# A change to a kernel

A Trainium2 kernel in raw Bass. Each change is traced through the code before it is run; then its result is given, and at the end why.

## The inputs

From the reference program:

~~~python
kernel_name = 'mk_early_fusion_d1_tok_img768_r4_1a9aac'
~~~

The reference program's inputs, by name, type and shape:

~~~text
x: float32 [2, 3, 64, 64]
txt: float32 [2, 128, 192]
L0_tok_W0: float32 [64, 48]
L0_tok_b0: float32 [64]
L0_tok_W1: float32 [64, 192]
L0_tok_b1: float32 [64]
L0_tok_W2: float32 [64, 768]
L0_tok_b2: float32 [64]
L0_tok_Wf: float32 [192, 192]
L0_tok_bf: float32 [192]
L0_tok_idx0: int32 [4096]
L0_tok_idx1: int32 [1024]
L0_tok_idx2: int32 [256]
L0_attn_w_qkv: float32 [192, 576]
L0_attn_b_qkv: float32 [576]
L0_attn_w_out: float32 [192, 192]
L0_attn_b_out: float32 [192]
L0_ffn_w_router: float32 [4, 192]
L0_ffn_gamma1: float32 [192]
L0_ffn_beta1: float32 [192]
L0_ffn_w1: float32 [1344, 192]
L0_ffn_b1: float32 [1344]
L0_ffn_w2: float32 [384, 960]
L0_ffn_b2: float32 [384]
~~~

## The kernel

This version passes the check below. Parts that the changes do not touch are left out, as marked.

~~~python
from contextlib import ExitStack
import numpy as np
import concourse.bass as bass
from concourse import mybir
F32 = mybir.dt.float32
F32R = mybir.dt.float32r
BF16 = mybir.dt.bfloat16
U32 = mybir.dt.uint32
ALU = mybir.AluOpType
ACT = mybir.ActivationFunctionType
AX_X = mybir.AxisListType.X
P = 128
B = 2
IMG = 64
CH = 3
GP = 16
EMBED = 64
D = 192
D2 = D - P
IMG_TOK = 256
TXT_TOK = 128
SEQ = IMG_TOK + TXT_TOK
TOK = B * SEQ
NT = TOK // P
TB = SEQ // P
H = 12
HD = D // H
SLOT = 64
PAIRS = H // 2
HEADS = B * H
GROUP = 3
GROUPS = HEADS // GROUP
AHEAD = 6
VW = HD + 1
MLP = 4 * D
MT = MLP // P
E = 4
CAP = SEQ // 2
BLOCKS = [0, 24, 48, 96, 192]
KC = MT + 2
def constants():
    def interp(n_in):
        pos = np.clip((np.arange(IMG_TOK) + 0.5) * (n_in / IMG_TOK) - 0.5, 0, n_in - 1)
        i0 = np.floor(pos).astype(int)
        i1 = np.minimum(i0 + 1, n_in - 1)
        w = pos - i0
        a = np.zeros((B, n_in, B, IMG_TOK), np.float32)
        for b in range(B):
            a[b, i0, b, np.arange(IMG_TOK)] += (1.0 - w).astype(np.float32)
            a[b, i1, b, np.arange(IMG_TOK)] += w.astype(np.float32)
        return a.reshape(B * n_in, B * IMG_TOK)
    wide = np.zeros((P, P + 512 + 16), np.float32)
    wide[:, :P] = np.eye(P)
    wide[:, P:P + 512] = interp(64)
    wide[:, P + 512 + 7] = 1.0
    small = np.zeros((32, 512 + E * P + B * (D + 1)), np.float32)
    small[:, :512] = interp(16)
    for e in range(E):
        small[[e, E + e, 2 * E + e], 512 + e * P:512 + (e + 1) * P] = 1.0
    for b in range(B):
        at = 512 + E * P + b * (D + 1)
        for e in range(E):
            small[b * E + e, at:at + BLOCKS[e + 1]] = 1.0
            small[b * E + e, at + D] = 1.0
    return wide, small
def ring_uses():
    uses = []
    for step in range(-AHEAD, HEADS + 1):
        head = step + AHEAD
        if head < HEADS:
            uses += [("S", head, qt) for qt in range(TB)]
        if 0 < head <= HEADS and head % GROUP == 0:
            uses.append(("M", head // GROUP - 1))
    return uses
def early_fusion(nc, rows0, rows1, rows2, idx0, idx1, idx2, w0, w1, w2, tok_bias, wf, bf, txt,
                 wqkv, wout, wr, gb, fc1, fc2, wide, small, out):
    uses = ring_uses()
    use_at = {u: n for n, u in enumerate(uses)}
    with ExitStack() as ctx:
        def sb(name, shape, dt=F32):
            return ctx.enter_context(nc.sbuf_tensor(name, shape, dt))
        def sem(name):
            return ctx.enter_context(nc.semaphore(name))
        psum = ctx.enter_context(nc.psum_tensor("psum", [P, 8, 512], F32))
        wide_sb = sb("wide_sb", [P, P + 512 + 16])
        small_sb = sb("small_sb", [32, 512 + E * P + B * (D + 1)])
        eye = wide_sb[:, 0:P]
        interp1 = wide_sb[:, P:P + 512]
        interp2 = small_sb[:, 0:512]
        eye_bf = sb("eye_bf", [P, P], BF16)
        pick_col = sb("pick_col", [P, 15], BF16)
        spread = sb("spread", [3 * E, E, P], BF16)
        masks = small_sb[0:B * E, 512 + E * P:].rearrange("p (b d) -> p b d", b=B)
        ix0 = sb("ix0", [P, 32], U32)
        ix1 = sb("ix1", [P, 8], U32)
        ix2 = sb("ix2", [P, 2], U32)
# ... lines 97 to 102 left out
        wqkv_a = sb("wqkv_a", [P, 3 * D])
        wqkv_b = sb("wqkv_b", [D2 + 1, 3 * D])
# ... lines 105 to 107 left out
        wr_b = sb("wr_b", [D2, E])
        gb_a = sb("gb_a", [P, 2])
        gb_b = sb("gb_b", [D2, 2])
        fc1_a = sb("fc1_a", [P, MLP + 3 * D])
        fc1_b = sb("fc1_b", [D2 + 1, MLP + 3 * D])
        fc2_in = sb("fc2_in", [P, KC, 2 * D])
        fc2_sb = fc2_in[:, :, 0:D]
        gat0 = sb("gat0", [P, 32, 6])
        gat1 = sb("gat1", [P, 8, 24])
        gat2 = sb("gat2", [P, 2, 96])
# ... lines 118 to 122 left out
        turned2 = sb("turned2", [96, 8, B, 16])
        level1 = sb("level1", [P, EMBED])
        level2 = sb("level2", [32, EMBED])
        levels = sb("levels", [EMBED, 3, 512])
        hid = sb("hid", [P, NT, D])
        xn = sb("xn", [P, NT, D])
        stats = sb("stats", [P, NT, 6])
# ... lines 130 to 132 left out
        half = sb("half", [P, NT])
# ... lines 134 to 136 left out
        nat_k = sb("nat_k", [P, 2, H, SLOT])
        q_t = sb("q_t", [P, PAIRS, TOK], F32R)
        k_t = sb("k_t", [P, PAIRS, TOK], F32R)
        v_sb = sb("v_sb", [P, NT, H, VW])
        neg_max = sb("neg_max", [P, 3, TB, GROUP])
        max_row = sb("max_row", [GROUP, 2, SEQ], F32R)
        prob = sb("prob", [P, 3, TB, SEQ])
        den = sb("den", [P, 2, GROUP * TB])
        att = sb("att", [P, NT, D])
        att_a = sb("att_a", [P, TOK])
        att_b = sb("att_b", [D2 + 1, TOK])
# ... lines 148 to 153 left out
        rest = sb("rest", [P, NT, 2, E])
        gate_rows = sb("gate_rows", [3 * E, NT, P], BF16)
        beats = sb("beats", [P, 4, SEQ], BF16)
        ones_row = sb("ones_row", [B * E, SEQ])
        rank = sb("rank", [B * E, SEQ])
        inside = sb("inside", [B * E, SEQ])
        last_rank = sb("last_rank", [B * E, 1])
        room = sb("room", [B * E, 1])
        at_edge = sb("at_edge", [B * E, SEQ])
        place = sb("place", [B * E, SEQ])
        chosen = sb("chosen", [B * E, SEQ])
        weight = sb("weight", [P, NT, E])
        weight_d = sb("weight_d", [P, NT, D])
        acc = sb("acc", [P, NT, D])
        gelu = sb("gelu", [P, MT, TOK])
        gate_all = gelu[:, 0:E, :].rearrange("p c (b n) -> p b c n", b=B)
        z = y0
        in_idx = sem("in_idx")
        in_tok = sem("in_tok")
        in_txt = sem("in_txt")
        in_qkv = sem("in_qkv")
        in_out = sem("in_out")
        in_fc1 = sem("in_fc1")
        in_fc2 = sem("in_fc2")
        got1 = sem("got1")
        got2 = sem("got2")
        got0 = sem("got0")
        consts_ready = sem("consts_ready")
        apart = sem("apart")
        pe_tok = sem("pe_tok")
        ev_tok = sem("ev_tok")
        ev_level = sem("ev_level")
        dve_done = sem("dve_done")
# ... lines 187 to 190 left out
        pe_turn = sem("pe_turn")
        turned = sem("turned")
        qkv_done = sem("qkv_done")
        high_ready = sem("high_ready")
        low_ready = sem("low_ready")
# ... lines 196 to 201 left out
        rows_in = [[sem(f"rows_in_{n}_{layer}") for n in range(GROUPS)] for layer in range(2)]
        s2_done = sem("s2_done")
        exp_ready = sem("exp_ready")
        av_done = sem("av_done")
        norm_ready = sem("norm_ready")
        proj_done = sem("proj_done")
        hid_ready = sem("hid_ready")
        logits_done = sem("logits_done")
# ... lines 210 to 229 left out
        def s1_count(layer, head, qt):
            return layer * HEADS * TB + head * TB + qt + 1
        @block.sync
        def _(sp):
            sp.dma_start(ix1[:], idx1).then_inc(in_idx, 16)
            sp.dma_start(ix2[:], idx2).then_inc(in_idx, 16)
            sp.dma_start(ix0[:], idx0).then_inc(in_idx, 16)
            for dst, src in ((wide_sb, wide), (small_sb, small), (w1_sb, w1), (w2_sb, w2), (w0_sb, w0),
                             (tok_bias_sb, tok_bias), (wf_sb, wf)):
                sp.dma_start(dst[:], src).then_inc(in_tok, 16)
            sp.dma_start(bf_sb[:], bf[0:1, :].to_broadcast([P, D])).then_inc(in_tok, 16)
            for b in range(B):
                sp.dma_start(hid[:, TB * b + TB - 1, :], txt[b]).then_inc(in_txt, 16)
            sp.dma_start(wqkv_a[:], wqkv[0:P]).then_inc(in_qkv, 16)
            sp.dma_start(wqkv_b[:], wqkv[P:]).then_inc(in_qkv, 16)
            sp.dma_start(wout_a[:], wout[0:P]).then_inc(in_out, 16)
            sp.dma_start(wout_b[:], wout[P:]).then_inc(in_out, 16)
            sp.dma_start(wr_a[:], wr[0:P]).then_inc(in_out, 16)
            sp.dma_start(wr_b[:], wr[P:]).then_inc(in_out, 16)
            sp.dma_start(gb_a[:], gb[0:P]).then_inc(in_out, 16)
            sp.dma_start(gb_b[:], gb[P:]).then_inc(in_out, 16)
            sp.dma_start(fc1_a[:], fc1[0:P]).then_inc(in_fc1, 16)
            sp.dma_start(fc1_b[:], fc1[P:]).then_inc(in_fc1, 16)
            sp.dma_start(fc2_in[:, 0:KC - 1, :], fc2[0:(KC - 1) * P].rearrange("(c p) d -> p c d", p=P)).then_inc(in_fc2, 16)
            sp.dma_start(fc2_in[0:D2 + 1, KC - 1, :], fc2[(KC - 1) * P:]).then_inc(in_fc2, 16)
            for layer in range(2):
                for g in range(GROUPS):
                    sp.wait_ge(rows_ready, layer * GROUPS + g + 1)
                    for n in range(GROUP):
                        b, h = divmod(g * GROUP + n, H)
                        at = SLOT * (h % 2) + 3 * HD
                        sp.dma_start(q_t[at:at + 1, h // 2, b * SEQ:(b + 1) * SEQ].bitcast(F32),
                                     max_row[n:n + 1, g % 2, :].bitcast(F32)).then_inc(rows_in[layer][g], 16)
            for t in range(NT):
                b, p = divmod(t, TB)
                sp.wait_ge(z_ready, t + 1)
                sp.dma_start(out[b, p * P:(p + 1) * P, :], z[:, t, :]).then_inc(stored, 16)
            sp.wait_ge(stored, 16 * NT)
        @block.gpsimd
        def _(pool):
            pool.wait_ge(in_idx, 48)
            def gather(dst, rows, index, done):
                nc.gpsimd.indirect_dma_start(
                    out=dst, out_offset=None, in_=rows,
                    in_offset=bass.IndirectOffsetOnAxis(ap=index, axis=0)).then_inc(done, 16)
            for j in range(8):
                gather(gat1[:, j, :], rows1, ix1[:, j:j + 1], got1)
            for j in range(2):
                gather(gat2[:, j, :], rows2, ix2[:, j:j + 1], got2)
            for j in range(32):
                gather(gat0[:, j, :], rows0, ix0[:, j:j + 1], got0)
            pool.wait_ge(consts_ready, 1)
            for n in range(3):
                pool.wait_ge(mv_ready, n + 1)
                pool.tensor_tensor(rstd[:], var_eps[:], half[:], ALU.pow).then_inc(rstd_ready, 1)
        @block.tensor
        def _(pe):
            mm = nc.tensor.matmul
            pe.wait_ge(in_tok, 128)
# ... lines 289 to 324 left out
            def turn(src, t, bank, done):
                nc.tensor.transpose(psum[:, bank, 0:P], src[:, t, 0:P], eye)
                nc.tensor.transpose(psum[0:D2, bank, P:2 * P], src[:, t, P:D], eye).then_inc(done, 1)
            def project(layer, weights, at):
                wa, wb = weights
                def stacks(t):
                    pe.wait_ge(high_ready, 2 * (layer * NT + t + 1))
                    pe.wait_ge(low_ready, layer * NT + t + 1)
                    for u in range(3):
                        n = 3 * (layer * NT + t) + u
                        if n >= 2:
                            pe.wait_ge(stack_ready, n - 1)
                        for i in range(4):
                            c = 4 * u + i
                            nat = (nat_q, nat_k)[c // PAIRS]
                            pair = c % PAIRS
                            last = nc.tensor.transpose(
                                psum[:, 6 + n % 2, i * P:(i + 1) * P],
                                nat[:, t % 2, 2 * pair:2 * pair + 2, :], eye)
                        last.then_inc(stack_psum, 1)
                for t in range(NT):
                    if layer == 0:
                        pe.wait_ge(xn_ready, t + 1)
                        if t >= 2:
                            pe.wait_ge(turned, t - 1)
                        turn(xn, t, 4 + t % 2, pe_turn)
                        pe.wait_ge(turned, t + 1)
                    else:
                        pe.wait_ge(hin_ready, t // TB + 1)
                    if t >= 2:
                        pe.wait_ge(high_ready, 2 * (layer * NT + t - 1))
                        pe.wait_ge(low_ready, layer * NT + t - 1)
                    tok = slice(t * P, (t + 1) * P)
                    for bank, w in ((2 * (t % 2), slice(at, at + 2 * D)),
                                    (2 * (t % 2) + 1, slice(at + 2 * D, at + 3 * D))):
                        n = w.stop - w.start
                        mm(psum[:, bank, 0:n], x_a[:, tok], wa[:, w], start=True, stop=False)
                        last = mm(psum[:, bank, 0:n], x_b[:, tok], wb[:, w], start=False, stop=True)
                    last.then_inc(qkv_done, 1)
                    if t >= 1:
                        stacks(t - 1)
                stacks(NT - 1)
            def attention(layer):
                def free_ring_bank(n):
                    if n < 2:
                        return
                    if uses[n - 2][0] == "S":
                        pe.wait_ge(max_ready, s1_count(layer, uses[n - 2][1], uses[n - 2][2]))
                    else:
                        pe.wait_ge(rows_ready, layer * GROUPS + uses[n - 2][1] + 1)
                def scores_for_max(head):
                    b, h = divmod(head, H)
                    rows = slice(SLOT * (h % 2), SLOT * (h % 2) + 3 * HD)
                    for qt in range(TB):
                        n = use_at[("S", head, qt)]
                        free_ring_bank(n)
                        mm(psum[:, n % 2, 0:SEQ], q_t[rows, h // 2, b * SEQ + qt * P:b * SEQ + (qt + 1) * P],
                           k_t[rows, h // 2, b * SEQ:(b + 1) * SEQ], start=True, stop=True).then_inc(s1_done, 1)
                def turn_maxima(g):
                    n = use_at[("M", g)]
                    free_ring_bank(n)
                    pe.wait_ge(max_ready, s1_count(layer, g * GROUP + GROUP - 1, TB - 1))
                    for qt in range(TB):
                        last = nc.tensor.transpose(psum[0:GROUP, n % 2, qt * P:(qt + 1) * P],
                                                   neg_max[:, g % 3, qt, :], eye)
                    last.then_inc(rows_psum, 1)
                def scores_for_exp(head):
                    b, h = divmod(head, H)
                    rows = slice(SLOT * (h % 2), SLOT * (h % 2) + 3 * HD + 1)
                    if head % GROUP == 0:
                        pe.wait_ge(rows_in[layer][head // GROUP], 16 * GROUP)
                    for kt in range(TB):
                        n = layer * HEADS * TB + head * TB + kt
                        if n >= 4:
                            pe.wait_ge(exp_ready, n - 3)
                        mm(psum[:, 2 + n % 4, 0:SEQ], k_t[rows, h // 2, b * SEQ + kt * P:b * SEQ + (kt + 1) * P],
                           q_t[rows, h // 2, b * SEQ:(b + 1) * SEQ], start=True, stop=True).then_inc(s2_done, 1)
                def weigh_values(head):
                    b, h = divmod(head, H)
                    g, hl = divmod(head, GROUP)
                    if hl == 0 and g >= 2:
                        pe.wait_ge(norm_ready, layer * GROUPS + g - 1)
                    pe.wait_ge(exp_ready, s1_count(layer, head, TB - 1))
                    for qt in range(TB):
                        at = (hl * TB + qt) * VW
                        for kt in range(TB):
                            last = mm(psum[:, 6 + g % 2, at:at + VW], prob[:, head % 3, kt, qt * P:(qt + 1) * P],
                                      v_sb[:, TB * b + kt, h, :], start=kt == 0, stop=kt == TB - 1)
                    last.then_inc(av_done, 1)
                pe.wait_ge(stack_ready, 3 * NT * (layer + 1))
                for step in range(-AHEAD, HEADS + 1):
                    if 0 <= step < HEADS:
                        scores_for_exp(step)
                    head = step + AHEAD
                    if head < HEADS:
                        scores_for_max(head)
                    if 0 < head <= HEADS and head % GROUP == 0:
                        turn_maxima(head // GROUP - 1)
                    if step >= 1:
                        weigh_values(step - 1)
            pe.wait_ge(in_qkv, 32)
            project(0, (wqkv_a, wqkv_b), 0)
            attention(0)
            pe.wait_ge(in_out, 96)
            for t in range(NT):
                pe.wait_ge(norm_ready, GROUPS // B * (t // TB + 1))
                if t >= 2:
                    pe.wait_ge(turned, NT + t - 1)
                turn(att, t, t % 2, pe_turn)
                pe.wait_ge(turned, NT + t + 1)
                if t >= 2:
                    pe.wait_ge(hid_ready, t - 1)
                tok = slice(t * P, (t + 1) * P)
                mm(psum[:, 2 + t % 2, 0:D], att_a[:, tok], wout_a[:], start=True, stop=False)
                mm(psum[:, 2 + t % 2, 0:D], att_b[:, tok], wout_b[:], start=False, stop=True).then_inc(proj_done, 1)
            for t in range(NT):
                pe.wait_ge(xn_ready, NT + t + 1)
# ... lines 442 to 482 left out
            last.then_inc(chosen_psum, 1)
            pe.wait_ge(in_fc1, 32)
            for n in range(B * MT):
                b, f = divmod(n, MT)
# ... lines 487 to 490 left out
                mm(psum[:, 4 + n % 2, 0:SEQ], fc1_a[:, f * P:(f + 1) * P], x_a[:, tok], start=True, stop=False)
                mm(psum[:, 4 + n % 2, 0:SEQ], fc1_b[:, f * P:(f + 1) * P], x_b[:, tok],
                   start=False, stop=True).then_inc(fc1_done, 1)
            project(1, (fc1_a, fc1_b), MLP)
            attention(1)
            for t in range(NT):
                pe.wait_ge(norm_ready, GROUPS + GROUPS // B * (t // TB + 1))
                if t >= 2:
                    pe.wait_ge(turned, 4 * NT + t - 1)
                turn(att, t, t % 2, pe_turn)
                if t == 0:
                    pe.wait_ge(gelu_ready, B * MT)
                if t >= 2:
                    pe.wait_ge(z_ready, t - 1)
# ... lines 505 to 509 left out
                mm(psum[:, 2 + t % 2, 0:D], att_b[:, tok], fc2_sb[0:D2 + 1, MT + 1, :],
                   start=False, stop=True).then_inc(fc2_done, 1)
        @block.scalar
        def _(act):
# ... lines 514 to 522 left out
            def copy_turned(n, bank, dst_a, dst_b):
                t = n % NT
                tok = slice(t * P, (t + 1) * P)
                act.wait_ge(pe_turn, n + 1)
                act.activation(dst_a[:, tok], psum[:, bank, 0:P], ACT.Copy)
                act.activation(dst_b[0:D2, tok], psum[0:D2, bank, P:2 * P], ACT.Copy).then_inc(turned, 1)
# ... lines 529 to 540 left out
            def project(layer):
                for t in range(NT):
                    if layer == 0:
                        copy_turned(t, 4 + t % 2, x_a, x_b)
                    act.wait_ge(qkv_done, layer * NT + t + 1)
                    if t == 0:
                        act.wait_ge(consts_ready, 1)
                    if layer * NT + t >= 2:
                        act.wait_ge(stack_psum, 3 * (layer * NT + t - 1))
                    src = psum[:, 2 * (t % 2), 0:2 * D].rearrange("p (s h d) -> p s h d", s=2, h=H)
                    for s, nat, slots in ((0, nat_q, (0, 2)), (1, nat_k, (0, 1))):
                        dst = nat[:, t % 2].bitcast(F32R)
                        for n, slot in enumerate(slots):
                            last = act.activation(dst[:, :, slot * HD:(slot + 1) * HD], src[:, s], ACT.Copy)
                        last.then_inc(high_ready, 1)
                    if t >= 1:
                        stacks(layer, t - 1)
                stacks(layer, NT - 1)
            def attention(layer):
                for step in range(-AHEAD, HEADS + 1):
                    if 0 <= step < HEADS:
                        for kt in range(TB):
                            n = layer * HEADS * TB + step * TB + kt
                            act.wait_ge(s2_done, n + 1)
                            if layer * HEADS + step >= 3:
                                act.wait_ge(av_done, layer * HEADS + step - 2)
                            act.activation(prob[:, step % 3, kt, :], psum[:, 2 + n % 4, 0:SEQ], ACT.Exp,
                                           scale=float(HD) ** -0.5).then_inc(exp_ready, 1)
                    head = step + AHEAD
                    if 0 < head <= HEADS and head % GROUP == 0:
                        g = head // GROUP - 1
                        act.wait_ge(rows_psum, layer * GROUPS + g + 1)
                        if g >= 2:
                            act.wait_ge(rows_in[layer][g - 2], 16 * GROUP)
                        elif layer:
                            act.wait_ge(rows_in[0][GROUPS - 2 + g], 16 * GROUP)
                        act.activation(max_row[:, g % 2, :], psum[0:GROUP, use_at[("M", g)] % 2, 0:SEQ],
                                       ACT.Copy).then_inc(rows_ready, 1)
            project(0)
            attention(0)
            for t in range(NT):
                copy_turned(NT + t, t % 2, att_a, att_b)
            for t in range(NT):
                copy_turned(2 * NT + t, 4 + t % 2, xf_a, xf_b)
            act.wait_ge(logits_in, 1)
            act.activation(gate[:], gate[:], ACT.Exp).then_inc(exp4_ready, 1)
            for t in range(NT):
                tok = slice(t * P, (t + 1) * P)
                act.wait_ge(pe_turn, 3 * NT + t + 1)
                act.activation(x_a[:, tok], psum[:, 4 + t % 2, 0:P], ACT.Identity, scale=gb_a[:, 0:1], bias=gb_a[:, 1:2])
                act.activation(x_b[0:D2, tok], psum[0:D2, 4 + t % 2, P:2 * P], ACT.Identity,
# ... lines 592 to 595 left out
            for b in range(B):
                for e in range(E):
                    n = b * E + e
                    act.wait_ge(spread_done, n + 1)
                    act.activation(gate_all[:, b, e, :], psum[:, n % 4, 0:SEQ], ACT.Copy).then_inc(gate_all_ready, 1)
            for n in range(B * MT):
                b, f = divmod(n, MT)
                act.wait_ge(fc1_done, n + 1)
                act.activation(gelu[:, f, b * SEQ:(b + 1) * SEQ], psum[:, 4 + n % 2, 0:SEQ], ACT.Gelu).then_inc(gelu_ready, 1)
            project(1)
            attention(1)
            for t in range(NT):
                copy_turned(4 * NT + t, t % 2, att_a, att_b)
        @block.vector
        def _(dve):
            chain = [0]
            def link(instruction):
                chain[0] += 1
                instruction.then_inc(dve_done, 1)
                dve.wait_ge(dve_done, chain[0])
            dve.memset(half[:], -0.5)
            dve.memset(x_b[D2:D2 + 1, :], 1.0)
            dve.memset(att_b[D2:D2 + 1, :], 1.0)
            dve.memset(v_sb[:], 1.0)
            dve.memset(ones_row[:], 1.0)
            dve.memset(nat_q[:], 0.0)
            dve.memset(nat_k[:], 1.0).then_inc(consts_ready, 1)
            dve.wait_ge(in_tok, 128)
# ... lines 624 to 634 left out
            dve.wait_ge(pe_tok, 3)
            dve.tensor_copy(level1[:], psum[:, 2, 0:EMBED]).then_inc(ev_tok, 1)
            dve.wait_ge(pe_tok, 4)
            dve.tensor_copy(level2[:], psum[0:32, 3, 0:EMBED]).then_inc(ev_tok, 1)
            dve.wait_ge(got0, 32 * 16)
            for gt in range(2):
                last = dve.tensor_copy(own0[:, gt], gat0[:, GP * gt:GP * (gt + 1), :].rearrange("p j (b c) -> p b j c", b=B))
            last.then_inc(apart, 1)
# ... lines 643 to 647 left out
            dve.wait_ge(in_txt, 32)
            def layer_norm(n, src, dst, eps, ready):
                for t in range(NT):
                    last = dve.bn_stats(stats[:, t, :], src[:, t, :])
                link(last)
                for t in range(NT):
                    last = dve.bn_aggr(mv[:, t, :], stats[:, t, :])
                link(last)
                dve.tensor_scalar(var_eps[:], mv[:, :, 1], eps, None, ALU.add).then_inc(mv_ready, 1)
                dve.wait_ge(rstd_ready, n + 1)
                for t in range(NT):
                    dve.tensor_scalar(dst[:, t, :], src[:, t, :], mv[:, t, 0:1], rstd[:, t:t + 1],
                                      ALU.subtract, ALU.mult).then_inc(ready, 1)
            def project(layer):
                for t in range(NT):
                    dve.wait_ge(high_ready, 2 * (layer * NT + t + 1))
                    bank = psum[:, 2 * (t % 2), 0:2 * D].rearrange("p (s h d) -> p s h d", s=2, h=H)
                    dve.tensor_tensor(nat_q[:, t % 2, :, HD:2 * HD].bitcast(F32R), bank[:, 0], nat_q[:, t % 2, :, 0:HD], ALU.subtract)
                    dve.tensor_tensor(nat_k[:, t % 2, :, 2 * HD:3 * HD].bitcast(F32R), bank[:, 1], nat_k[:, t % 2, :, 0:HD], ALU.subtract)
                    dve.tensor_copy(v_sb[:, t, :, 0:HD], psum[:, 2 * (t % 2) + 1, 0:D].rearrange("p (h d) -> p h d", h=H))\
                       .then_inc(low_ready, 1)
            def attention(layer):
                def normalise(g):
                    b, h0 = divmod(g * GROUP, H)
                    dve.wait_ge(av_done, layer * HEADS + (g + 1) * GROUP)
                    o = psum[:, 6 + g % 2, 0:GROUP * TB * VW].rearrange("p (n d) -> p n d", d=VW)
                    link(dve.reciprocal(den[:, g % 2, :], o[:, :, HD]))
                    dst = att[:, TB * b:TB * (b + 1), h0 * HD:(h0 + GROUP) * HD].rearrange("p q (h d) -> p h q d", h=GROUP)
                    dve.tensor_tensor(dst, o[:, :, 0:HD].rearrange("p (h q) d -> p h q d", h=GROUP),
                                      den[:, g % 2, :].rearrange("p (h q o) -> p h q o", h=GROUP, o=1).to_broadcast([P, GROUP, TB, HD]),
                                      ALU.mult).then_inc(norm_ready, 1)
                for step in range(-AHEAD, HEADS + 1):
                    head = step + AHEAD
                    if head < HEADS:
                        g, hl = divmod(head, GROUP)
                        for qt in range(TB):
                            dve.wait_ge(s1_done, s1_count(layer, head, qt))
                            if hl == 0 and qt == 0 and g >= 3:
                                dve.wait_ge(rows_psum, layer * GROUPS + g - 2)
                            dve.tensor_reduce(neg_max[:, g % 3, qt, hl:hl + 1], psum[:, use_at[("S", head, qt)] % 2, 0:SEQ],
                                              AX_X, ALU.max, negate=True).then_inc(max_ready, 1)
                    if step >= 1 and step % GROUP == 0:
                        normalise(step // GROUP - 1)
            layer_norm(0, hid, xn, 1e-5, xn_ready)
            project(0)
# ... lines 693 to 723 left out
                dve.tensor_scalar(beats[:, n % 4, :], gate_all[:, b, e, :], gate[:, TB * b + mt, e:e + 1], None,
                                  ALU.is_lt).then_inc(beats_ready, 1)
            dve.wait_ge(counted, B * E * TB)
            link(dve.tensor_copy(rank[:], psum[0:B * E, 6, 0:SEQ]))
            link(dve.tensor_scalar(inside[:], rank[:], float(CAP), None, ALU.is_lt))
            link(dve.tensor_tensor(place[:], rank[:], inside[:], ALU.mult))
            link(dve.tensor_reduce(last_rank[:], place[:], AX_X, ALU.max))
# ... lines 731 to 737 left out
            for b in range(B):
                tok = slice(b * SEQ, (b + 1) * SEQ)
                dve.wait_ge(coef_psum, b + 1)
                dve.tensor_tensor(x_a[:, tok], x_a[:, tok], psum[:, b, 0:SEQ], ALU.mult)
                dve.tensor_tensor(x_b[:, tok], x_b[:, tok], psum[0:D2 + 1, 2 + b, 0:SEQ], ALU.mult).then_inc(hin_ready, 1)
            dve.wait_ge(chosen_psum, 1)
            for b in range(B):
# ... lines 745 to 750 left out
                n = BLOCKS[e + 1] - BLOCKS[e]
                dve.tensor_copy(weight_d[:, :, BLOCKS[e]:BLOCKS[e + 1]],
                                weight[:, :, e:e + 1].to_broadcast([P, NT, n]))
            dve.wait_ge(in_fc2, 32)
            dve.tensor_tensor(fc2_sb[:, 0:KC - 1, :], fc2_in[:, 0:KC - 1, 0:D], fc2_in[:, 0:KC - 1, D:2 * D], ALU.add)
            link(dve.tensor_tensor(fc2_sb[0:D2 + 1, KC - 1, :], fc2_in[0:D2 + 1, KC - 1, 0:D],
                                   fc2_in[0:D2 + 1, KC - 1, D:2 * D], ALU.add))
            project(1)
            attention(1)
            for t in range(NT):
                dve.wait_ge(fc2_done, t + 1)
                link(dve.tensor_tensor(z[:, t, :], psum[:, 2 + t % 2, 0:D], weight_d[:, t, :], ALU.mult))
                dve.tensor_tensor(z[:, t, :], z[:, t, :], acc[:, t, :], ALU.add).then_inc(z_ready, 1)
def kernel(x, txt, L0_tok_W0, L0_tok_b0, L0_tok_W1, L0_tok_b1, L0_tok_W2, L0_tok_b2, L0_tok_Wf, L0_tok_bf,
           L0_tok_idx0, L0_tok_idx1, L0_tok_idx2, L0_attn_w_qkv, L0_attn_b_qkv, L0_attn_w_out, L0_attn_b_out,
# ... lines 766 to 770 left out
    def patches(p):
        h = IMG // p
        t = x.reshape(B, CH, h, p, h, p).transpose(2, 4, 0, 3, 5, 1)
        return t.reshape(h * h, B * p * p * CH)
    def index(name, shape, order):
        i = a[name].view(np.uint32)
        return i.reshape(shape).transpose(order)
    wide, small = constants()
# ... lines 779 to 801 left out
    args = [nc.dram_tensor(k, v.shape, mybir.dt.from_np(v.dtype), kind="ExternalInput").ap() for k, v in arrays.items()]
    out = nc.dram_tensor("out", (B, SEQ, D), F32, kind="ExternalOutput").ap()
# ... lines 804 to 807 left out
~~~

## The check

Each version is built for the chip and then run in the instruction-level simulator with its race detector on. The run must end, and the outputs must be finite and agree with the reference within bounds. A version can fail by a data race, a semaphore race, a deadlock, NaN or inf, wrong values, a read of memory that it has not written, or a refusal by the build. The simulator fills memory that was never written with NaN and refuses most reads of bytes that still belong to an earlier tile.

## Change 1, to the kernel above

~~~diff
--- before.py
+++ after.py
@@ -30,14 +30,18 @@
 HEADS = B * H
 GROUP = 3
 GROUPS = HEADS // GROUP
+POOL_LOW = (0, 1)
 AHEAD = 6
-VW = HD + 1
+GW = GROUP * HD
+VN = GW + GROUP
+VW = 2 * GW + GROUP
 MLP = 4 * D
 MT = MLP // P
 E = 4
 CAP = SEQ // 2
 BLOCKS = [0, 24, 48, 96, 192]
 KC = MT + 2
+MERGE = 512 + E * P + B * (D + 1)
 def constants():
     def interp(n_in):
         pos = np.clip((np.arange(IMG_TOK) + 0.5) * (n_in / IMG_TOK) - 0.5, 0, n_in - 1)
@@ -53,8 +57,10 @@
     wide[:, :P] = np.eye(P)
     wide[:, P:P + 512] = interp(64)
     wide[:, P + 512 + 7] = 1.0
-    small = np.zeros((32, 512 + E * P + B * (D + 1)), np.float32)
-    small[:, :512] = interp(16)
+    small = np.zeros((P, MERGE + VN), np.float32)
+    small[:32, :512] = interp(16)
+    small[:VN, MERGE:] = np.eye(VN)
+    small[VN:VW, MERGE:MERGE + GW] = np.eye(GW)
     for e in range(E):
         small[[e, E + e, 2 * E + e], 512 + e * P:512 + (e + 1) * P] = 1.0
     for b in range(B):
@@ -65,12 +71,14 @@
     return wide, small
 def ring_uses():
     uses = []
-    for step in range(-AHEAD, HEADS + 1):
+    for step in range(-AHEAD, HEADS + 2):
         head = step + AHEAD
         if head < HEADS:
             uses += [("S", head, qt) for qt in range(TB)]
         if 0 < head <= HEADS and head % GROUP == 0:
             uses.append(("M", head // GROUP - 1))
+        if step > GROUP and step % GROUP == 1:
+            uses.append(("O", step // GROUP - 1))
     return uses
 def early_fusion(nc, rows0, rows1, rows2, idx0, idx1, idx2, w0, w1, w2, tok_bias, wf, bf, txt,
                  wqkv, wout, wr, gb, fc1, fc2, wide, small, out):
@@ -83,14 +91,14 @@
             return ctx.enter_context(nc.semaphore(name))
         psum = ctx.enter_context(nc.psum_tensor("psum", [P, 8, 512], F32))
         wide_sb = sb("wide_sb", [P, P + 512 + 16])
-        small_sb = sb("small_sb", [32, 512 + E * P + B * (D + 1)])
+        small_sb = sb("small_sb", [P, MERGE + VN])
         eye = wide_sb[:, 0:P]
         interp1 = wide_sb[:, P:P + 512]
-        interp2 = small_sb[:, 0:512]
+        interp2 = small_sb[0:32, 0:512]
         eye_bf = sb("eye_bf", [P, P], BF16)
         pick_col = sb("pick_col", [P, 15], BF16)
         spread = sb("spread", [3 * E, E, P], BF16)
-        masks = small_sb[0:B * E, 512 + E * P:].rearrange("p (b d) -> p b d", b=B)
+        masks = small_sb[0:B * E, 512 + E * P:MERGE].rearrange("p (b d) -> p b d", b=B)
         ix0 = sb("ix0", [P, 32], U32)
         ix1 = sb("ix1", [P, 8], U32)
         ix2 = sb("ix2", [P, 2], U32)
@@ -108,10 +116,10 @@
         wr_b = sb("wr_b", [D2, E])
         gb_a = sb("gb_a", [P, 2])
         gb_b = sb("gb_b", [D2, 2])
-        fc1_a = sb("fc1_a", [P, MLP + 3 * D])
-        fc1_b = sb("fc1_b", [D2 + 1, MLP + 3 * D])
-        fc2_in = sb("fc2_in", [P, KC, 2 * D])
-        fc2_sb = fc2_in[:, :, 0:D]
+        fc1_a = sb("fc1_a", [P, MLP])
+        fc1_b = sb("fc1_b", [D2 + 1, MLP])
+        fc2_sb = sb("fc2_sb", [P, KC, D])
+        gelu = sb("gelu", [P, MT, TOK])
         gat0 = sb("gat0", [P, 32, 6])
         gat1 = sb("gat1", [P, 8, 24])
         gat2 = sb("gat2", [P, 2, 96])
@@ -123,7 +131,8 @@
         turned2 = sb("turned2", [96, 8, B, 16])
         level1 = sb("level1", [P, EMBED])
         level2 = sb("level2", [32, EMBED])
-        levels = sb("levels", [EMBED, 3, 512])
+        levels = gelu[0:EMBED, 0:2, :].rearrange("p c n -> p (c n)").rearrange("p (l n) -> p l n", l=3)
+        fc2_b = gelu[:, 4:MT, :].rearrange("p c n -> p (c n)").rearrange("p (c d) -> p c d", c=KC)
         hid = sb("hid", [P, NT, D])
         xn = sb("xn", [P, NT, D])
         stats = sb("stats", [P, NT, 6])
@@ -137,11 +146,15 @@
         nat_k = sb("nat_k", [P, 2, H, SLOT])
         q_t = sb("q_t", [P, PAIRS, TOK], F32R)
         k_t = sb("k_t", [P, PAIRS, TOK], F32R)
-        v_sb = sb("v_sb", [P, NT, H, VW])
+        v_sb = sb("v_sb", [P, NT, H, VW + 1], F32R)
+        merge = small_sb[0:VW, MERGE:MERGE + VN]
         neg_max = sb("neg_max", [P, 3, TB, GROUP])
         max_row = sb("max_row", [GROUP, 2, SEQ], F32R)
-        prob = sb("prob", [P, 3, TB, SEQ])
-        den = sb("den", [P, 2, GROUP * TB])
+        prob = sb("prob", [P, 2, TB, SEQ])
+        prob_high = sb("prob_high", [P, 2, TB, SEQ], F32R)
+        prob_low = sb("prob_low", [P, 2, TB, SEQ], F32R)
+        out_t = sb("out_t", [VW, 2, SEQ])
+        den = sb("den", [P, 2, TB, GROUP])
         att = sb("att", [P, NT, D])
         att_a = sb("att_a", [P, TOK])
         att_b = sb("att_b", [D2 + 1, TOK])
@@ -154,18 +167,17 @@
         rest = sb("rest", [P, NT, 2, E])
         gate_rows = sb("gate_rows", [3 * E, NT, P], BF16)
         beats = sb("beats", [P, 4, SEQ], BF16)
-        ones_row = sb("ones_row", [B * E, SEQ])
-        rank = sb("rank", [B * E, SEQ])
-        inside = sb("inside", [B * E, SEQ])
+        ones_row = prob[0:B * E, 1, 2, :]
+        rank = prob[0:B * E, 0, 0, :]
+        inside = prob[0:B * E, 0, 1, :]
         last_rank = sb("last_rank", [B * E, 1])
         room = sb("room", [B * E, 1])
-        at_edge = sb("at_edge", [B * E, SEQ])
-        place = sb("place", [B * E, SEQ])
-        chosen = sb("chosen", [B * E, SEQ])
+        at_edge = prob[0:B * E, 0, 2, :]
+        place = prob[0:B * E, 1, 0, :]
+        chosen = prob[0:B * E, 1, 1, :]
         weight = sb("weight", [P, NT, E])
-        weight_d = sb("weight_d", [P, NT, D])
-        acc = sb("acc", [P, NT, D])
-        gelu = sb("gelu", [P, MT, TOK])
+        weight_d = xn
+        acc = hid
         gate_all = gelu[:, 0:E, :].rearrange("p c (b n) -> p b c n", b=B)
         z = y0
         in_idx = sem("in_idx")
@@ -179,6 +191,7 @@
         got2 = sem("got2")
         got0 = sem("got0")
         consts_ready = sem("consts_ready")
+        v_zeroed = sem("v_zeroed")
         apart = sem("apart")
         pe_tok = sem("pe_tok")
         ev_tok = sem("ev_tok")
@@ -202,7 +215,12 @@
         rows_in = [[sem(f"rows_in_{n}_{layer}") for n in range(GROUPS)] for layer in range(2)]
         s2_done = sem("s2_done")
         exp_ready = sem("exp_ready")
+        high_probs = sem("high_probs")
+        low_probs_v = sem("low_probs_v")
+        low_probs_p = sem("low_probs_p")
         av_done = sem("av_done")
+        out_t_ready = sem("out_t_ready")
+        out_done = sem("out_done")
         norm_ready = sem("norm_ready")
         proj_done = sem("proj_done")
         hid_ready = sem("hid_ready")
@@ -248,10 +266,15 @@
             sp.dma_start(wr_b[:], wr[P:]).then_inc(in_out, 16)
             sp.dma_start(gb_a[:], gb[0:P]).then_inc(in_out, 16)
             sp.dma_start(gb_b[:], gb[P:]).then_inc(in_out, 16)
-            sp.dma_start(fc1_a[:], fc1[0:P]).then_inc(in_fc1, 16)
-            sp.dma_start(fc1_b[:], fc1[P:]).then_inc(in_fc1, 16)
-            sp.dma_start(fc2_in[:, 0:KC - 1, :], fc2[0:(KC - 1) * P].rearrange("(c p) d -> p c d", p=P)).then_inc(in_fc2, 16)
-            sp.dma_start(fc2_in[0:D2 + 1, KC - 1, :], fc2[(KC - 1) * P:]).then_inc(in_fc2, 16)
+            sp.dma_start(fc1_a[:], fc1[0:P, 0:MLP]).then_inc(in_fc1, 16)
+            sp.dma_start(fc1_b[:], fc1[P:, 0:MLP]).then_inc(in_fc1, 16)
+            for half, dst in enumerate((fc2_sb, fc2_b)):
+                cols = slice(half * D, (half + 1) * D)
+                sp.dma_start(dst[:, 0:KC - 1, :], fc2[0:(KC - 1) * P, cols].rearrange("(c p) d -> p c d", p=P)).then_inc(in_fc2, 16)
+                sp.dma_start(dst[0:D2 + 1, KC - 1, :], fc2[(KC - 1) * P:, cols]).then_inc(in_fc2, 16)
+            sp.wait_ge(qkv_done, NT)
+            sp.dma_start(wqkv_a[:], fc1[0:P, MLP:]).then_inc(in_qkv, 16)
+            sp.dma_start(wqkv_b[:], fc1[P:, MLP:]).then_inc(in_qkv, 16)
             for layer in range(2):
                 for g in range(GROUPS):
                     sp.wait_ge(rows_ready, layer * GROUPS + g + 1)
@@ -265,6 +288,12 @@
                 sp.wait_ge(z_ready, t + 1)
                 sp.dma_start(out[b, p * P:(p + 1) * P, :], z[:, t, :]).then_inc(stored, 16)
             sp.wait_ge(stored, 16 * NT)
+        def low_probs(engine, layer, head, kt, done):
+            engine.wait_ge(high_probs, layer * HEADS + head + 1)
+            if layer * HEADS + head >= 2:
+                engine.wait_ge(av_done, layer * HEADS + head - 1)
+            engine.tensor_tensor(prob_low[:, head % 2, kt, :], prob[:, head % 2, kt, :],
+                                 prob_high[:, head % 2, kt, :].bitcast(F32), ALU.subtract).then_inc(done, 1)
         @block.gpsimd
         def _(pool):
             pool.wait_ge(in_idx, 48)
@@ -279,9 +308,15 @@
             for j in range(32):
                 gather(gat0[:, j, :], rows0, ix0[:, j:j + 1], got0)
             pool.wait_ge(consts_ready, 1)
-            for n in range(3):
+            def root(n):
                 pool.wait_ge(mv_ready, n + 1)
                 pool.tensor_tensor(rstd[:], var_eps[:], half[:], ALU.pow).then_inc(rstd_ready, 1)
+            for layer in range(2):
+                for n in range(layer, 2 * layer + 1):
+                    root(n)
+                for head in range(HEADS):
+                    for kt in POOL_LOW:
+                        low_probs(pool, layer, head, kt, low_probs_p)
         @block.tensor
         def _(pe):
             mm = nc.tensor.matmul
@@ -370,6 +405,8 @@
                         return
                     if uses[n - 2][0] == "S":
                         pe.wait_ge(max_ready, s1_count(layer, uses[n - 2][1], uses[n - 2][2]))
+                    elif uses[n - 2][0] == "O":
+                        pe.wait_ge(norm_ready, layer * GROUPS + uses[n - 2][1] + 1)
                     else:
                         pe.wait_ge(rows_ready, layer * GROUPS + uses[n - 2][1] + 1)
                 def scores_for_max(head):
@@ -403,16 +440,29 @@
                     b, h = divmod(head, H)
                     g, hl = divmod(head, GROUP)
                     if hl == 0 and g >= 2:
-                        pe.wait_ge(norm_ready, layer * GROUPS + g - 1)
-                    pe.wait_ge(exp_ready, s1_count(layer, head, TB - 1))
+                        pe.wait_ge(out_t_ready, layer * GROUPS + g - 1)
+                    pe.wait_ge(high_probs, layer * HEADS + head + 1)
+                    for kt in range(TB):
+                        for half in (prob_high, prob_low):
+                            if half is prob_low:
+                                if kt in POOL_LOW:
+                                    pe.wait_ge(low_probs_p, len(POOL_LOW) * (layer * HEADS + head) + POOL_LOW.index(kt) + 1)
+                                else:
+                                    pe.wait_ge(low_probs_v, layer * HEADS + head + 1)
+                            last = mm(psum[0:VW, 6 + g % 2, 0:SEQ], v_sb[:, TB * b + kt, h, 0:VW],
+                                      half[:, head % 2, kt, :], start=hl == 0 and kt == 0 and half is prob_high,
+                                      stop=hl == GROUP - 1 and kt == TB - 1 and half is prob_low)
+                    last.then_inc(av_done, 1)
+                def turn_output(g):
+                    n = use_at[("O", g)]
+                    free_ring_bank(n)
+                    pe.wait_ge(out_t_ready, layer * GROUPS + g + 1)
                     for qt in range(TB):
-                        at = (hl * TB + qt) * VW
-                        for kt in range(TB):
-                            last = mm(psum[:, 6 + g % 2, at:at + VW], prob[:, head % 3, kt, qt * P:(qt + 1) * P],
-                                      v_sb[:, TB * b + kt, h, :], start=kt == 0, stop=kt == TB - 1)
-                    last.then_inc(av_done, 1)
+                        last = mm(psum[:, n % 2, qt * VN:(qt + 1) * VN], out_t[:, g % 2, qt * P:(qt + 1) * P], merge,
+                                  start=True, stop=True)
+                    last.then_inc(out_done, 1)
                 pe.wait_ge(stack_ready, 3 * NT * (layer + 1))
-                for step in range(-AHEAD, HEADS + 1):
+                for step in range(-AHEAD, HEADS + 2):
                     if 0 <= step < HEADS:
                         scores_for_exp(step)
                     head = step + AHEAD
@@ -420,7 +470,9 @@
                         scores_for_max(head)
                     if 0 < head <= HEADS and head % GROUP == 0:
                         turn_maxima(head // GROUP - 1)
-                    if step >= 1:
+                    if step > GROUP and step % GROUP == 1:
+                        turn_output(step // GROUP - 1)
+                    if 1 <= step <= HEADS:
                         weigh_values(step - 1)
             pe.wait_ge(in_qkv, 32)
             project(0, (wqkv_a, wqkv_b), 0)
@@ -491,7 +543,8 @@
                 mm(psum[:, 4 + n % 2, 0:SEQ], fc1_a[:, f * P:(f + 1) * P], x_a[:, tok], start=True, stop=False)
                 mm(psum[:, 4 + n % 2, 0:SEQ], fc1_b[:, f * P:(f + 1) * P], x_b[:, tok],
                    start=False, stop=True).then_inc(fc1_done, 1)
-            project(1, (fc1_a, fc1_b), MLP)
+            pe.wait_ge(in_qkv, 64)
+            project(1, (wqkv_a, wqkv_b), 0)
             attention(1)
             for t in range(NT):
                 pe.wait_ge(norm_ready, GROUPS + GROUPS // B * (t // TB + 1))
@@ -562,10 +615,19 @@
                         for kt in range(TB):
                             n = layer * HEADS * TB + step * TB + kt
                             act.wait_ge(s2_done, n + 1)
-                            if layer * HEADS + step >= 3:
-                                act.wait_ge(av_done, layer * HEADS + step - 2)
-                            act.activation(prob[:, step % 3, kt, :], psum[:, 2 + n % 4, 0:SEQ], ACT.Exp,
+                            if layer * HEADS + step >= 2 and kt == 0:
+                                act.wait_ge(low_probs_v, layer * HEADS + step - 1)
+                                act.wait_ge(low_probs_p, len(POOL_LOW) * (layer * HEADS + step - 1))
+                            act.activation(prob[:, step % 2, kt, :], psum[:, 2 + n % 4, 0:SEQ], ACT.Exp,
                                            scale=float(HD) ** -0.5).then_inc(exp_ready, 1)
+                        act.wait_ge(exp_ready, n + 1)
+                        if layer * HEADS + step >= 2:
+                            act.wait_ge(av_done, layer * HEADS + step - 1)
+                        act.activation(prob_high[:, step % 2], prob[:, step % 2], ACT.Copy).then_inc(high_probs, 1)
+                    if step >= GROUP and step % GROUP == 0:
+                        g = step // GROUP - 1
+                        act.wait_ge(av_done, layer * HEADS + (g + 1) * GROUP)
+                        act.activation(out_t[:, g % 2, :], psum[0:VW, 6 + g % 2, 0:SEQ], ACT.Copy).then_inc(out_t_ready, 1)
                     head = step + AHEAD
                     if 0 < head <= HEADS and head % GROUP == 0:
                         g = head // GROUP - 1
@@ -616,8 +678,10 @@
             dve.memset(half[:], -0.5)
             dve.memset(x_b[D2:D2 + 1, :], 1.0)
             dve.memset(att_b[D2:D2 + 1, :], 1.0)
-            dve.memset(v_sb[:], 1.0)
-            dve.memset(ones_row[:], 1.0)
+            dve.memset(v_sb[:].bitcast(F32), 0.0).then_inc(v_zeroed, 1)
+            dve.wait_ge(v_zeroed, 1)
+            for hl in range(GROUP):
+                dve.memset(v_sb[:, :, hl:H:GROUP, GW + hl:GW + hl + 1].bitcast(F32), 1.0)
             dve.memset(nat_q[:], 0.0)
             dve.memset(nat_k[:], 1.0).then_inc(consts_ready, 1)
             dve.wait_ge(in_tok, 128)
@@ -636,6 +700,10 @@
             dve.tensor_copy(level1[:], psum[:, 2, 0:EMBED]).then_inc(ev_tok, 1)
             dve.wait_ge(pe_tok, 4)
             dve.tensor_copy(level2[:], psum[0:32, 3, 0:EMBED]).then_inc(ev_tok, 1)
+            dve.wait_ge(in_fc2, 64)
+            dve.tensor_tensor(fc2_sb[:, 0:KC - 1, :], fc2_sb[:, 0:KC - 1, :], fc2_b[:, 0:KC - 1, :], ALU.add)
+            link(dve.tensor_tensor(fc2_sb[0:D2 + 1, KC - 1, :], fc2_sb[0:D2 + 1, KC - 1, :],
+                                   fc2_b[0:D2 + 1, KC - 1, :], ALU.add))
             dve.wait_ge(got0, 32 * 16)
             for gt in range(2):
                 last = dve.tensor_copy(own0[:, gt], gat0[:, GP * gt:GP * (gt + 1), :].rearrange("p j (b c) -> p b j c", b=B))
@@ -664,19 +732,28 @@
                     bank = psum[:, 2 * (t % 2), 0:2 * D].rearrange("p (s h d) -> p s h d", s=2, h=H)
                     dve.tensor_tensor(nat_q[:, t % 2, :, HD:2 * HD].bitcast(F32R), bank[:, 0], nat_q[:, t % 2, :, 0:HD], ALU.subtract)
                     dve.tensor_tensor(nat_k[:, t % 2, :, 2 * HD:3 * HD].bitcast(F32R), bank[:, 1], nat_k[:, t % 2, :, 0:HD], ALU.subtract)
-                    dve.tensor_copy(v_sb[:, t, :, 0:HD], psum[:, 2 * (t % 2) + 1, 0:D].rearrange("p (h d) -> p h d", h=H))\
-                       .then_inc(low_ready, 1)
+                    v = psum[:, 2 * (t % 2) + 1, 0:D].rearrange("p (g h d) -> p g h d", h=GROUP, d=HD)
+                    dst = v_sb[:, t].rearrange("p (g h) w -> p g h w", h=GROUP)
+                    for hl in range(GROUP):
+                        high = dst[:, :, hl, hl * HD:(hl + 1) * HD]
+                        last = dve.tensor_copy(high, v[:, :, hl, :])
+                    link(last)
+                    for hl in range(GROUP):
+                        high = dst[:, :, hl, hl * HD:(hl + 1) * HD]
+                        last = dve.tensor_tensor(dst[:, :, hl, VN + hl * HD:VN + (hl + 1) * HD], v[:, :, hl, :],
+                                                 high.bitcast(F32), ALU.subtract)
+                    last.then_inc(low_ready, 1)
             def attention(layer):
                 def normalise(g):
                     b, h0 = divmod(g * GROUP, H)
-                    dve.wait_ge(av_done, layer * HEADS + (g + 1) * GROUP)
-                    o = psum[:, 6 + g % 2, 0:GROUP * TB * VW].rearrange("p (n d) -> p n d", d=VW)
-                    link(dve.reciprocal(den[:, g % 2, :], o[:, :, HD]))
-                    dst = att[:, TB * b:TB * (b + 1), h0 * HD:(h0 + GROUP) * HD].rearrange("p q (h d) -> p h q d", h=GROUP)
-                    dve.tensor_tensor(dst, o[:, :, 0:HD].rearrange("p (h q) d -> p h q d", h=GROUP),
-                                      den[:, g % 2, :].rearrange("p (h q o) -> p h q o", h=GROUP, o=1).to_broadcast([P, GROUP, TB, HD]),
+                    dve.wait_ge(out_done, layer * GROUPS + g + 1)
+                    o = psum[:, use_at[("O", g)] % 2, 0:TB * VN].rearrange("p (q n) -> p q n", q=TB)
+                    link(dve.reciprocal(den[:, g % 2], o[:, :, GW:VN]))
+                    dst = att[:, TB * b:TB * (b + 1), h0 * HD:(h0 + GROUP) * HD].rearrange("p q (h d) -> p q h d", h=GROUP)
+                    dve.tensor_tensor(dst, o[:, :, 0:GW].rearrange("p q (h d) -> p q h d", h=GROUP),
+                                      den[:, g % 2].rearrange("p q (h o) -> p q h o", o=1).to_broadcast([P, TB, GROUP, HD]),
                                       ALU.mult).then_inc(norm_ready, 1)
-                for step in range(-AHEAD, HEADS + 1):
+                for step in range(-AHEAD, HEADS + 2):
                     head = step + AHEAD
                     if head < HEADS:
                         g, hl = divmod(head, GROUP)
@@ -686,7 +763,9 @@
                                 dve.wait_ge(rows_psum, layer * GROUPS + g - 2)
                             dve.tensor_reduce(neg_max[:, g % 3, qt, hl:hl + 1], psum[:, use_at[("S", head, qt)] % 2, 0:SEQ],
                                               AX_X, ALU.max, negate=True).then_inc(max_ready, 1)
-                    if step >= 1 and step % GROUP == 0:
+                    if 0 <= step < HEADS:
+                        low_probs(dve, layer, step, TB - 1, low_probs_v)
+                    if step > GROUP and step % GROUP == 1:
                         normalise(step // GROUP - 1)
             layer_norm(0, hid, xn, 1e-5, xn_ready)
             project(0)
@@ -724,6 +803,7 @@
                 dve.tensor_scalar(beats[:, n % 4, :], gate_all[:, b, e, :], gate[:, TB * b + mt, e:e + 1], None,
                                   ALU.is_lt).then_inc(beats_ready, 1)
             dve.wait_ge(counted, B * E * TB)
+            dve.memset(ones_row[:], 1.0)
             link(dve.tensor_copy(rank[:], psum[0:B * E, 6, 0:SEQ]))
             link(dve.tensor_scalar(inside[:], rank[:], float(CAP), None, ALU.is_lt))
             link(dve.tensor_tensor(place[:], rank[:], inside[:], ALU.mult))
@@ -751,10 +831,6 @@
                 n = BLOCKS[e + 1] - BLOCKS[e]
                 dve.tensor_copy(weight_d[:, :, BLOCKS[e]:BLOCKS[e + 1]],
                                 weight[:, :, e:e + 1].to_broadcast([P, NT, n]))
-            dve.wait_ge(in_fc2, 32)
-            dve.tensor_tensor(fc2_sb[:, 0:KC - 1, :], fc2_in[:, 0:KC - 1, 0:D], fc2_in[:, 0:KC - 1, D:2 * D], ALU.add)
-            link(dve.tensor_tensor(fc2_sb[0:D2 + 1, KC - 1, :], fc2_in[0:D2 + 1, KC - 1, 0:D],
-                                   fc2_in[0:D2 + 1, KC - 1, D:2 * D], ALU.add))
             project(1)
             attention(1)
             for t in range(NT):
~~~

### Trace

1. Hunks in order.
- Constants: `POOL_LOW`=(0,1), GW=48, VN=51, VW=99, MERGE=512+512+386=1410.
- `small` becomes [128,1461] and gains the `merge` matrix. `ring_uses` adds ("O",g) at steps 4,7,…,25.
- `small_sb`, `interp2`, `masks` are resliced. `fc1_a/b` shrink. `fc2_sb` is its own tensor. `levels` and `fc2_b` alias `gelu`.
- `v_sb` becomes [P,6,12,100] F32R. `prob` has 2 slots. `prob_high`, `prob_low`, `out_t` are new. `ones_row`…`chosen` alias `prob`. `weight_d`=`xn`, `acc`=`hid`.
- New semaphores: `v_zeroed`, `high_probs`, `low_probs_v`, `low_probs_p`, `out_t_ready`, `out_done`.
- SP: four fc2 DMAs on `in_fc2`, and a reload of `wqkv_a/b` after `qkv_done`≥6.
- `low_probs` runs on Pool (kt 0,1) and DVE (kt 2).
- PE: `weigh_values` writes banks 6/7, partitions 0:99. `turn_output` writes ring banks 0/1. A new wait `in_qkv`≥64.
- ACT: new exp waits, a copy to `prob_high`, a copy to `out_t`.
- DVE: memsets, an early fc2 add, the V high/low split, `normalise`, a moved `ones_row` memset.

2. The name `half`. In the SP block, `for half, dst in enumerate(...)` binds a local of that function, and in `weigh_values` likewise. Pool's `root` and DVE's `memset(half[:], -0.5)` still resolve to the outer tensor.

3. Aliases in `gelu`, flat row 6×768.
- `levels` takes 0:1536 = 3×512. `fc2_b` takes 3072:4608 = 8×192. These are disjoint.
- `gate_all` covers chunks 0:4, so it never touches `fc2_b`.
- ACT's Gelu writes chunks 4 and 5 after attention(0). That needs DVE's `max_ready`, issued after the `link` on the fc2 add.
- The add reads `[:,0:7]` and `[0:65,7]` of both tensors, which are exactly what the four DMAs write. `in_fc2`≥64 is 4×16.

4. SBUF growth per partition, in bytes.
- Removed: fc1 4608, `fc2_in` net 6144, `levels` 6144, five rows plus `ones_row` 9216, `weight_d`+`acc` 9216, `prob` 4608. Total 39936.
- Added: `v_sb` 28800−4896=23904, `prob_high/low` 18432, `out_t` 3072, `small_sb` 204. Total 45612.
- Net is +5676. The full total cannot be formed, because allocations are left out.

5. `in_qkv`. The first pair gives 32. The reload is issued only after `qkv_done`≥6, which follows PE's `wait_ge(in_qkv, 32)` and the last matmul reading the weights. So 32 can be met only by the first pair, and 64 only by all four.

6. Low/high chain for global head k.
- ACT exp(k) into slot k%2 waits `low_probs_v`≥k−1 (head k−2 done) and `low_probs_p`≥2(k−1) (both of head k−2). For k=2 these are 1 and 2.
- The `prob_high` copy waits `exp_ready`≥3k+3 and `av_done`≥k−1.
- `low_probs` waits `high_probs`≥k+1 and `av_done`≥k−1.
- PE waits `low_probs_p`≥2k+1 and 2k+2, and `low_probs_v`≥k+1.
- Each semaphore has one incrementing engine. Pool and DVE write different kt slices. Both operands of Pool are SBUF.

7. Is there a cycle?
- PE step s issues S2(s), S1(s+6), M, O, then weigh(s−1). DVE step s issues reduces(s+6), low(s), normalise.
- low(s) needs high(s), which needs weigh(s−2) from PE step s−1.
- S1 at step s+1, qt0, waits on a reduce from DVE step s issued before low(s).
- At step 4 the ring runs S(10,0..2), O0. `turn_output(0)` waits for reduce S(10,1) and `out_t_ready`≥1. ACT step 3 gives the latter after `av_done`≥3, from weigh(2) at PE step 3.
- S(11,1) waits `norm_ready`≥1, from DVE step 4 after low(4), which needs weigh(2) only.
- At the tail, uses run S(23,2), M7, O5 (step 19), O6 (22), O7 (25). The waits are max, `rows_ready` 8 and `norm_ready` 6, all reachable.
- Pool: root(0), layer 0 heads, root(1), root(2), layer 1 heads, which fits the DVE order. No deadlock.

8. Banks 6/7. `start` is set only on the first of 18 matmuls of a group, and one group is open per bank. The Trainium skill, "PSUM — Partial Sum Buffer", states that this first matmul clears the written-bits of the bank. Group g≥2 waits `out_t_ready`≥g−1, the copy of group g−2. In `turn_output` the three start/stop matmuls write disjoint 51-column pieces and nothing accumulates across them.

9. `out_t` slot g%2 is rewritten by ACT for g+2 at step 3g+9, after `av_done`≥3g+9. That increment comes from a matmul issued after `turn_output(g)` at step 3g+4. Matmuls complete in program order (Trainium skill, "TensorE: Matmul & The Clock Gate"), so this closes.

10. Values.
- `v_sb` holds high at hl·16, one at 48+hl, low at 51+hl·16, and zero elsewhere.
- The output rows are 0:48 Vhigh·P, 48:51 sums, 51:99 Vlow·P.
- `merge` adds rows 51:99 onto columns 0:48. `den` is read at `GW:VN` in p q h order, which matches `dst`.
- Stationary [128,99] and moving [128,384] are both F32R. `out_t` and `merge` are both fp32, K=99.

11. `v_sb` writers.
- Zeroing is followed by `wait_ge(v_zeroed, 1)` before the ones.
- The high copies are followed by `link` before the subtract reads them. Each subtract has one PSUM input.
- The memsets write through an F32 view bytes that PE reads as F32R. The printed code writes `nat_q` by F32 memset, but PE reads it as F32. The Trainium skill does not say whether the build demands an F32R producer, so this stays open.

12. `ones_row` = `prob[0:8,1,2]`.
- Is the new memset ordered after earlier users of slot 1? Head 23's low(kt 2) on DVE read it, and many `link`s and cross-engine waits lie between.
- Its reader sits in lines 731–737, left out, behind at least four `link`s on the in-order DVE queue.

13. `prob` reuse in layer 1.
- ACT exp(24) overwrites `rank/inside/at_edge`, and exp(25) overwrites `place/chosen/ones_row`.
- ACT reaches there after `s2_done`, behind PE's project(1), which waits on `hin_ready` and `low_ready`. DVE raises these after its routing ops.
- PE's reads of `chosen` precede `chosen_psum` in program order. This closes.
- In the other direction, the first write to `rank` follows `counted`, behind weigh(23), which waited for all lows.

14. `weight_d`=`xn` and `acc`=`hid`.
- The `weight_d` writes follow `chosen_psum` and `coef_psum`. PE's turns after `xn_ready` waits are issued before `chosen_psum`. No printed line reads `xn` later, since project(1) skips `turn`.
- The lines writing `acc` and last writing `hid` (both in 693–723) are left out. No printed line reads `hid` after them.

15. Removed waits.
- `norm_ready` in `weigh_values` is replaced by `out_t_ready`.
- `in_fc2` moved earlier. PE's fc2 matmuls follow `norm_ready` of layer 1, long after the add.
- Layer 0's stacks no longer meet a DVE read of banks 6/7. ACT's `out_t` copy g=7 precedes `out_done`, so later PE writes to these banks are ordered.
- Ring uses n<2 in layer 1 follow `stack_ready`, behind DVE's `low_ready`.

16. Weighing. The printed lines show no race, cycle or unwritten read. The riskiest new access is ACT's exp into the two-slot `prob`, closed by `act.wait_ge(low_probs_v, …)` and `act.wait_ge(low_probs_p, …)`. Open points are SBUF space, the F32R producer question and the unseen `acc`/`hid` lines. The forecast is a pass, with a build refusal as the next most likely result.

Verdict before the run: it passes the check (chance of passing: 57 in 100).

### Result

The version failed with a data race.

~~~text
PsumBankConflict: PSUM bank conflict (core 0): PE WRITE(psum) and the earlier DVE READ(psum) both use PSUM bank 1, partitions 0-31, and nothing orders them: the earlier instruction is DVE instruction #205 and engine PE is only synchronized with DVE instructions through #203.
Prior Instruction I-3754 : DVE TensorTensor wait:S[dve_done]>=19 out=[dt.float32@att_set+720:[[1152, 128], [192, 3], [1, 48]]] in=[dt.float32@psum_set+512:[[4096, 128], [51, 3], [1, 48]], dt.float32@den_set+9:[[18, 128], [1, 9], [0, 16]]] op=AluOpType.mult  update:S[norm_ready]++1
Current Instruction I-1410 :  PE Matmult wait:S[norm_ready]>=4 out=[dt.float32@psum_set+512:[[4096, 128], [1, 128]]] in=[dt.float32@wide_sb_set:[[656, 128], [1, 128]], dt.float32@att_set+192:[[1152, 128], [1, 128]]] start_tensor_calc=True stop_tensor_calc=True is_transpose=True tile_size=(128, 128) tile_position=(0, 0) 
~~~

## Trying a fix

The message sets PE's transpose into bank 1, waiting only for `norm_ready`>=4, against DVE's earlier multiply #205. Offset 720 in `att` is 3·192+144, so h0=9 and g=7. `ring_uses` now has 72 S, 8 M and 8 O entries, so ("O", 7) is use 87, in bank 1. `normalise(7)` reads that bank, while `turn(att, 1, 1, pe_turn)` needs only batch 0's four groups. The read of O6 in bank 0 is covered: it precedes DVE's low(23), which `weigh_values(23)` awaits. Moving the outputs from banks 6/7 into the ring set this off. A repair can order the last normalise before the first reuse of bank 1, in both layers: the loop after `attention(1)` has the same short wait. Raising the two existing waits to all groups keeps the new ring layout.

~~~diff
--- before.py
+++ after.py
@@ -480,5 +480,5 @@
             pe.wait_ge(in_out, 96)
             for t in range(NT):
-                pe.wait_ge(norm_ready, GROUPS // B * (t // TB + 1))
+                pe.wait_ge(norm_ready, GROUPS)
                 if t >= 2:
                     pe.wait_ge(turned, NT + t - 1)
@@ -548,5 +548,5 @@
             attention(1)
             for t in range(NT):
-                pe.wait_ge(norm_ready, GROUPS + GROUPS // B * (t // TB + 1))
+                pe.wait_ge(norm_ready, 2 * GROUPS)
                 if t >= 2:
                     pe.wait_ge(turned, 4 * NT + t - 1)
~~~

The multiply of `normalise(7)` supplies the eighth increment in layer 0 and the sixteenth in layer 1, so both loops now start after the last DVE read of bank 1. The counts are reachable, because `turn_output(7)` is issued before either loop and `normalise(7)` needs nothing from it. The remaining risk is a fault later in the run that this one hid, chiefly at the aliases of `xn`, `hid` and `prob`, whose users are partly left out. A pass is likely. Chance of passing: 83 in 100.

The patched version passed the check.

The run shows that the two raised waits together suffice in the simulator; the patched version was not run on a chip. The patch cures the fault and keeps the ring layout. It adds a little more order than needed: the t=0 turn into bank 0 now waits for `normalise(7)` too, an overlap that a wait placed at t=1 would keep. No run tested the layer 1 hunk alone.

## Why change 1 failed

The rule comes from the message and the Trainium skill, "PSUM — Partial Sum Buffer": two engines on one bank × quadrant need ordering by a semaphore. On a chip an overlap raises a collision error, and the transpose can overwrite columns still to be read. Before the change, banks 0/1 were last read by the reduces and the `max_row` copy, covered by PE's `max_ready` and `rows_in` waits.

The trace in hindsight. No step visited the loop after `attention(0)`. Step 7 reached the tail, "O5 (step 19), O6 (22), O7 (25)", and counted PE's `norm_ready` wait there as 6, but tested only for deadlock. Step 15 checked entry into the ring, "Ring uses n<2 in layer 1 follow `stack_ready`", and not the exit. Asking which wait covers the read of O7 before the printed `turn(att, t, t % 2, pe_turn)` would have shown the conflict.

Step 16's "The printed lines show no race" is therefore false. Step 15's "Layer 0's stacks" is a slip, since layer 0's come before attention. The byte counts of step 4 hold. The open points on space and F32R were not faults for the build, which accepted the version, and the patched version passed with the `acc` and `hid` aliases in place.

To carry over. When a change moves an engine's PSUM read into other banks, find the next writer of those banks after the loop ends, including unchanged code. Check that some wait before that writer, on the reader's semaphore or on another as for O6, covers the last read.
